# Rescheduling MLP weight loads and splits and the second FiLM coefficient products within the attention loop

A Trainium2 kernel in raw Bass, reviewed for correctness before it was run.

## The reference

~~~python
import numpy as np
import jax
import jax.numpy as jnp
def _softmax(x, axis=-1):
    return jax.nn.softmax(x, axis=axis)
def _gelu(x):
    return jax.nn.gelu(x, approximate=True)
def _silu(x):
    return jax.nn.silu(x)
def _sigmoid(x):
    return jax.nn.sigmoid(x)
def _layernorm(x, axis=-1, eps=1e-05):
    m = jnp.mean(x, axis=axis, keepdims=True)
    v = jnp.var(x, axis=axis, keepdims=True)
    return (x - m) / jnp.sqrt(v + eps)
def _scatter_add(tgt, idx, src, axis=0):
    return tgt.at[idx].add(src)
def _segment_sum(src, seg, n):
    return jax.ops.segment_sum(src, seg, n)
kernel_name = 'mk_cond_seq_d1_seqx_r4_b30a02'
def setup_inputs(seed: int=0):
    np.random.seed(seed)
    _w = jnp.asarray
    def _rec_inputs():
        import jax
        import jax.numpy as jnp
        _rk = jax.random.key(seed)
        x = 7.22e-05 + 1 * jax.random.normal(jax.random.fold_in(_rk, 1), (2, 1024, 256), jnp.float32)
        _lenS = 1024 - jax.random.randint(jax.random.fold_in(_rk, 7), (2,), 0, max(1, 1024 // 4) + 1, jnp.int32)
        _lenS2 = 1024 - jax.random.randint(jax.random.fold_in(_rk, 8), (2,), 0, max(1, 1024 // 4) + 1, jnp.int32)
        cond_1024 = 0.0061147 + 1.02565 * jax.random.normal(jax.random.fold_in(_rk, 11), (2, 256), jnp.float32)
        return (x, cond_1024)
    x, cond_1024 = _rec_inputs()
    def _L0_cond_setup():
        import jax, jax.numpy as jnp
        import numpy as np
        DIM = 256
        MLP_RATIO = 4
        EPS = 1e-06
        def rmsnorm(x, w):
            return x * jax.lax.rsqrt(jnp.mean(x * x, axis=-1, keepdims=True) + EPS) * w
        def film(x, cond, w, b):
            ss = cond @ w + b
            scale, shift = jnp.split(ss, 2, axis=-1)
            return x * (1.0 + scale[:, None, :]) + shift[:, None, :]
        key = jax.random.key(seed)
        ks = jax.random.split(key, 16)
        B, N, D = (4, 512, DIM)
        H = D * MLP_RATIO
        s = lambda fan_in: 1.0 / np.sqrt(fan_in)
        return {'x': jax.random.normal(ks[0], (B, N, D), jnp.float32), 'cond': jax.random.normal(ks[1], (B, D), jnp.float32), 'norm1_w': jnp.ones((D,), jnp.float32), 'film1_w': jax.random.normal(ks[2], (D, 2 * D), jnp.float32) * s(D), 'film1_b': jnp.zeros((2 * D,), jnp.float32), 'q_w': jax.random.normal(ks[3], (D, D), jnp.float32) * s(D), 'q_b': jnp.zeros((D,), jnp.float32), 'k_w': jax.random.normal(ks[4], (D, D), jnp.float32) * s(D), 'k_b': jnp.zeros((D,), jnp.float32), 'v_w': jax.random.normal(ks[5], (D, D), jnp.float32) * s(D), 'v_b': jnp.zeros((D,), jnp.float32), 'proj_w': jax.random.normal(ks[6], (D, D), jnp.float32) * s(D), 'proj_b': jnp.zeros((D,), jnp.float32), 'norm2_w': jnp.ones((D,), jnp.float32), 'film2_w': jax.random.normal(ks[7], (D, 2 * D), jnp.float32) * s(D), 'film2_b': jnp.zeros((2 * D,), jnp.float32), 'mlp_w1': jax.random.normal(ks[8], (D, H), jnp.float32) * s(D), 'mlp_b1': jnp.zeros((H,), jnp.float32), 'mlp_w2': jax.random.normal(ks[9], (H, D), jnp.float32) * s(H), 'mlp_b2': jnp.zeros((D,), jnp.float32)}
    _L0_cond_all = _L0_cond_setup()
    _L0_cond_in = {k: v for k, v in _L0_cond_all.items() if k in ('norm1_w', 'film1_w', 'film1_b', 'q_w', 'q_b', 'k_w', 'k_b', 'v_w', 'v_b', 'proj_w', 'proj_b', 'norm2_w', 'film2_w', 'film2_b', 'mlp_w1', 'mlp_b1', 'mlp_w2', 'mlp_b2')}
    del _L0_cond_all
    return {'x': x, 'cond_1024': cond_1024, 'L0_cond_norm1_w': _L0_cond_in['norm1_w'], 'L0_cond_film1_w': _L0_cond_in['film1_w'], 'L0_cond_film1_b': _L0_cond_in['film1_b'], 'L0_cond_q_w': _L0_cond_in['q_w'], 'L0_cond_q_b': _L0_cond_in['q_b'], 'L0_cond_k_w': _L0_cond_in['k_w'], 'L0_cond_k_b': _L0_cond_in['k_b'], 'L0_cond_v_w': _L0_cond_in['v_w'], 'L0_cond_v_b': _L0_cond_in['v_b'], 'L0_cond_proj_w': _L0_cond_in['proj_w'], 'L0_cond_proj_b': _L0_cond_in['proj_b'], 'L0_cond_norm2_w': _L0_cond_in['norm2_w'], 'L0_cond_film2_w': _L0_cond_in['film2_w'], 'L0_cond_film2_b': _L0_cond_in['film2_b'], 'L0_cond_mlp_w1': _L0_cond_in['mlp_w1'], 'L0_cond_mlp_b1': _L0_cond_in['mlp_b1'], 'L0_cond_mlp_w2': _L0_cond_in['mlp_w2'], 'L0_cond_mlp_b2': _L0_cond_in['mlp_b2']}
def reference(x, cond_1024, L0_cond_norm1_w, L0_cond_film1_w, L0_cond_film1_b, L0_cond_q_w, L0_cond_q_b, L0_cond_k_w, L0_cond_k_b, L0_cond_v_w, L0_cond_v_b, L0_cond_proj_w, L0_cond_proj_b, L0_cond_norm2_w, L0_cond_film2_w, L0_cond_film2_b, L0_cond_mlp_w1, L0_cond_mlp_b1, L0_cond_mlp_w2, L0_cond_mlp_b2):
    import jax
    import jax.numpy as jnp
    def _L0_cond_ref(x, cond, norm1_w, film1_w, film1_b, q_w, q_b, k_w, k_b, v_w, v_b, proj_w, proj_b, norm2_w, film2_w, film2_b, mlp_w1, mlp_b1, mlp_w2, mlp_b2):
        import jax, jax.numpy as jnp
        import numpy as np
        DIM = 256
        MLP_RATIO = 4
        EPS = 1e-06
        def rmsnorm(x, w):
            return x * jax.lax.rsqrt(jnp.mean(x * x, axis=-1, keepdims=True) + EPS) * w
        def film(x, cond, w, b):
            ss = cond @ w + b
            scale, shift = jnp.split(ss, 2, axis=-1)
            return x * (1.0 + scale[:, None, :]) + shift[:, None, :]
        B, N, D = x.shape
        x_in = x
        h = film(rmsnorm(x, norm1_w), cond, film1_w, film1_b)
        Q = h @ q_w + q_b
        K = h @ k_w + k_b
        V = h @ v_w + v_b
        scores = jnp.einsum('bnd,bmd->bnm', Q, K) * D ** (-0.5)
        attn = jax.nn.softmax(scores, axis=-1)
        out = jnp.einsum('bnm,bmd->bnd', attn, V)
        x = x_in + (out @ proj_w + proj_b)
        x_in = x
        h = film(rmsnorm(x, norm2_w), cond, film2_w, film2_b)
        h = jax.nn.gelu(h @ mlp_w1 + mlp_b1, approximate=False) @ mlp_w2 + mlp_b2
        return x_in + h
    x = _L0_cond_ref(x, cond_1024, L0_cond_norm1_w, L0_cond_film1_w, L0_cond_film1_b, L0_cond_q_w, L0_cond_q_b, L0_cond_k_w, L0_cond_k_b, L0_cond_v_w, L0_cond_v_b, L0_cond_proj_w, L0_cond_proj_b, L0_cond_norm2_w, L0_cond_film2_w, L0_cond_film2_b, L0_cond_mlp_w1, L0_cond_mlp_b1, L0_cond_mlp_w2, L0_cond_mlp_b2)
    return x
_drawn_inputs = setup_inputs
def setup_inputs(seed=0):
    import zlib
    import numpy as np
    out = dict(_drawn_inputs(seed))
    spreads = {'L0_cond_norm1_w': (1.0, 0.2),
     'L0_cond_film1_b': (0.0, 0.1),
     'L0_cond_q_b': (0.0, 0.1),
     'L0_cond_k_b': (0.0, 0.1),
     'L0_cond_v_b': (0.0, 0.1),
     'L0_cond_proj_b': (0.0, 0.1),
     'L0_cond_norm2_w': (1.0, 0.2),
     'L0_cond_film2_b': (0.0, 0.1),
     'L0_cond_mlp_b1': (0.0, 0.1),
     'L0_cond_mlp_b2': (0.0, 0.1)}
    factors = {}
    for name, (base, spread) in spreads.items():
        noise = np.random.default_rng([zlib.crc32(name.encode()), seed]).standard_normal(out[name].shape)
        drawn = base * np.exp(spread * noise) if base else spread * noise
        out[name] = jnp.asarray(drawn.astype(out[name].dtype))
    for name, factor in factors.items():
        out[name] = (out[name] * factor).astype(out[name].dtype)
    return out
~~~

## The kernel before

This version passed the check below.

Parts that the change does not touch are left out, as marked.

~~~python
from contextlib import ExitStack
import concourse.bass as bass
from concourse import mybir
F32 = mybir.dt.float32
F32R = mybir.dt.float32r
ALU = mybir.AluOpType
ACT = mybir.ActivationFunctionType
AX_X = mybir.AxisListType.X
ds = bass.ds
P = 128
HI, LO = 0, 1
PASSES = [(LO, HI), (HI, LO), (HI, HI)]
EPS = 1e-6
NORM, FB, VB, B1 = (0, 8), (2, 10), 6, 14
NVEC = 22
def film_block_kernel(nc, x, vectors, rows, qk_weights, vp_weights, k_w, film1_wT, film2_wT, out_bias,
                      mlp_w1, mlp_w2, out):
    B, N, D = x.shape
    H = mlp_w1.shape[2]
    DT = D // P
    HT = H // P
    KT = N // P
    TILES = B * KT
    GT = 4
    GW = GT * P
    GROUPS = TILES // GT
    SCALE = float(D) ** -0.5
    LAG = 4
    EARLY = 4
    Q = 32
    QT = P // Q
    VW = D + 2
    assert (B, D, GROUPS, TILES % 2, GW) == (2, 256, 4, 0, 512)
    KW = D + 2
    ctx = ExitStack()
    with ctx:
        def sb(name, shape, dt=F32):
            return ctx.enter_context(nc.sbuf_tensor(name, shape, dt))
        def sem(name):
            return ctx.enter_context(nc.semaphore(name))
        psum = ctx.enter_context(nc.psum_tensor("psum", [P, 8, 512], F32))
# ... lines 42 to 52 left out
        crossing = nc.dram_tensor("crossing", [TILES, P, N], F32)
        rows_crossing = nc.dram_tensor("rows_crossing", [GROUPS, P, GT * D], F32)
        xn = sb("xn", [P, GT, D])
        h_full = sb("h_full", [P, DT, GW])
        ident = sb("ident", [P, P])
        vcol = sb("vcol", [P, NVEC])
# ... lines 59 to 78 left out
        QK_END, VP_END = DT * (D + KW), at[0]
# ... lines 80 to 82 left out
        turned = [turned_even[:, :], raw[:, VP_END:VP_END + N]]
        w1_raw, w2_raw = raw[:, 0:DT * H], raw[:, 0:HT * D]
        turned_rows = raw[:, 0:GT * D]
        columns_first = raw[:, GT * D:2 * GT * D].rearrange("p (a d j n) -> p a d j n", a=QT, d=DT, j=GT)
        flat_probs = probs[:, :, :].rearrange("p a n -> p (a n)")
        bv_wide = flat_probs[:, 0:DT * P].rearrange("p (t n) -> p t n", t=DT)
        wk = flat_probs[:, 256:256 + DT * D].rearrange("p (t n) -> p t n", t=DT)
        bias_rows = flat_probs[:, 768:768 + 2 * D].rearrange("p (r n) -> p r n", n=D)
        gelu_full = flat_probs[:, 0:1024].rearrange("p (a n) -> p a n", a=2)
        gelu = G_all[:, :, :, :, :].rearrange("p t a d n -> p (t a d n)").rearrange(
            "p (m a n) -> p m a n", m=HT, a=2)
        flat_probsT = probsT[:, :, :, :, :].rearrange("p a s k n -> p (a s k n)")
        qk_w = flat_probsT[:, 0:2 * DT * D].rearrange("p (a t n) -> p a t n", a=2, t=DT)
        vp_w = flat_probsT[:, 2 * DT * D:2 * DT * (D + VW)].rearrange(
            "p (a t n) -> p a t n", a=2, t=DT)
        w1_flat = w1[:, :, :, :].rearrange("p a t n -> p a (t n)")
        w2_flat = w2[:, :, :, :].rearrange("p a t n -> p a (t n)")
        def bank(i, w=512):
            return psum[:, i, 0:w]
        vec_in, wvp_in, rows_in, w1_in = map(sem, ("vec_in", "wvp_in", "rows_in", "w1_in"))
        w2_in = [sem(f"w2_in{n}") for n in range(4)]
        wqk_in = [sem(f"wqk_in{e}") for e in range(DT)]
        film_in = [sem("film1_in"), sem("film2_in")]
        x_in = [sem(f"x_in{g}") for g in range(GROUPS)]
        x_half_in = sem("x_half_in")
        turned_out = sem("turned_out")
        keys_in = [sem("keys_in_even"), sem("keys_in_odd")]
        stored = sem("stored")
        rows_turned, rows_out, columns_in = sem("rows_turned"), sem("rows_out"), sem("columns_in")
        zeroed, ident_ready, ones_ready = sem("zeroed"), sem("ident_ready"), sem("ones_ready")
        k_in, wide_in, film_sums = sem("k_in"), sem("wide_in"), sem("film_sums")
        shift_ready, coef_ready = sem("shift_ready"), sem("coef_ready")
        qk_done, qk_hi, qk_ready = sem("qk_done"), sem("qk_hi"), sem("qk_ready")
        vp_done, vp_hi, vp_ready = sem("vp_done"), sem("vp_hi"), sem("vp_ready")
        bias_ready = sem("bias_ready")
        wide_ready, addrow_done, addrow_ready = sem("wide_ready"), sem("addrow_done"), sem("addrow_ready")
        mlp_hi, mlp_ready = sem("mlp_hi"), sem("mlp_ready")
        sq_done, mean_done, rstd_done, xn_done = map(sem, ("sq_done", "mean_done", "rstd_done", "xn_done"))
        dve_sq_done = sem("dve_sq_done")
        xT_done, h_done, h_hi, h_ready = sem("xT_done"), sem("h_done"), sem("h_hi"), sem("h_ready")
        G_done, G_hi, G_ready = sem("G_done"), sem("G_hi"), sem("G_ready")
        V_done, V_hi, V_ready = sem("V_done"), sem("V_hi"), sem("V_ready")
        scores_done, max_done, exp_bias_ready = map(sem, ("scores_done", "max_done", "exp_bias_ready"))
        exp_done, blocks_turned, probsT_hi, probsT_ready = map(
            sem, ("exp_done", "blocks_turned", "probsT_hi", "probsT_ready"))
        inv_done, attn_done, residual_ready, rows_done = map(
            sem, ("inv_done", "attn_done", "residual_ready", "rows_done"))
        key_terms, bias2_added, bias_scaled = map(sem, ("key_terms", "bias2_added", "bias_scaled"))
        hidden_done, gelu_done, gelu_ready, mlp_done = map(
            sem, ("hidden_done", "gelu_done", "gelu_ready", "mlp_done"))
        x_v = x.rearrange("b (p t) n -> p b t n", t=KT)
        out_v = out.rearrange("b (p t) n -> p b t n", t=KT)
        block = ctx.enter_context(nc.Block())
        @block.sync
        def _(sp):
            def load(dst, src, done):
                sp.dma_start(dst, src).then_inc(done, 16)
            def load_x(g):
                b, t = divmod(g * GT, KT)
                load(x_rows[:, g * GT:(g + 1) * GT, :], x_v[:, b, t:t + GT, :], x_in[g])
            load(x_rows[:, 0:GT // 2, :], x_v[:, 0, 0:GT // 2, :], x_half_in)
            load(x_rows[:, GT // 2:GT, :], x_v[:, 0, GT // 2:GT, :], x_in[0])
            for e in range(DT):
                load(qk_raw[:, e, :], qk_weights[:, e, :], wqk_in[e])
            load(vcol[:, :], vectors, vec_in)
            load(cond_rows[0], rows[0:B, :].partition_broadcast(P), wide_in)
            load(film_wT[0], film1_wT, film_in[0])
            load(raw[:, QK_END:VP_END], vp_weights, wvp_in)
            load_x(1)
            load(wk, k_w, k_in)
            load(bias_rows[:, :, :], rows[B:B + 2, :].partition_broadcast(P), k_in)
            load(add_row[:, :, :], out_bias.partition_broadcast(P), rows_in)
            load_x(2)
            load_x(3)
            load(film_wT[1], film2_wT, film_in[1])
            sp.wait_ge(addrow_done, 1)
            load(w1_raw.rearrange("p (t n) -> p t n", t=DT), mlp_w1, w1_in)
            sp.wait_ge(coef_ready, B)
            sp.wait_ge(xT_done, GROUPS)
            load(cond_rows[1], rows[0:B, :].partition_broadcast(P), wide_in)
            for t in range(TILES):
                if 5 <= t < 9:
                    sp.wait_ge(mlp_ready, t - 4)
                    load(w2_raw[:, (t - 5) * 512:(t - 4) * 512].rearrange("p (t n) -> p t n", n=D),
                         mlp_w2[:, (t - 5) * 2:(t - 4) * 2, :], w2_in[t - 5])
                sp.wait_ge(turned_out, 16 * (t + 1))
                if t >= 2:
                    sp.wait_ge(probsT_ready, t - 1)
                for q in range(QT):
                    sp.dma_start(
                        keys_first[q * Q:(q + 1) * Q, t % 2, :, :, :].rearrange("p a k n -> p a (k n)"),
                        crossing[t, :, q * KT * Q:(q + 1) * KT * Q].rearrange("(a p) n -> p a n", p=Q),
                    ).then_inc(keys_in[t % 2], 16)
            def cross_rows(g):
                sp.wait_ge(rows_turned, g)
                sp.dma_start(rows_crossing[g, :, :], turned_rows).then_inc(rows_out, 16)
                sp.wait_ge(rows_out, 16 * g)
                sp.wait_ge(h_done, DT * (GROUPS + g))
                for q in range(QT):
                    sp.dma_start(
                        columns_first[q * Q:(q + 1) * Q, :, :, :, :].rearrange("p a d j n -> p a (d j n)"),
                        rows_crossing[g, :, q * GT * DT * Q:(q + 1) * GT * DT * Q].rearrange("(a p) n -> p a n", p=Q),
                    ).then_inc(columns_in, 16)
            def store_rows(g):
                b, first = divmod(g * GT, KT)
                for j in range(0, GT, 2):
                    sp.wait_ge(rows_done, TILES + g * GT + j + 2)
                    sp.dma_start(out_v[:, b, first + j:first + j + 2, :],
                                 x_rows[:, g * GT + j:g * GT + j + 2, :]).then_inc(stored, 16)
            cross_rows(1)
            cross_rows(2)
            store_rows(0)
            cross_rows(3)
            for g in range(1, GROUPS):
                store_rows(g)
            sp.wait_ge(stored, 16 * TILES // 2)
        @block.gpsimd
        def _(pool):
            pool.memset(ident[:, :], 0.0).then_inc(zeroed, 1)
            pool.memset(power[:, :], -0.5).then_inc(ones_ready, 1)
            pool.wait_ge(zeroed, 1)
            pool.affine_select(out=ident[:, :], in_=ident[:, :], compare_op=ALU.not_equal, fill=1.0,
                               base=0, pattern=[[-1, P]], channel_multiplier=1).then_inc(ident_ready, 1)
            pool.wait_ge(ones_ready, 1)
            def inverse_rms(n):
                cols = ds(n * GT, GT)
                pool.wait_ge(sq_done, n + 1)
                if n < GROUPS:
                    pool.wait_ge(dve_sq_done, n + 1)
                pool.tensor_scalar(meansq[:, cols], sumsq[:, cols], 1.0 / D, EPS, ALU.mult, ALU.add
                                   ).then_inc(mean_done, 1)
                pool.wait_ge(mean_done, n + 1)
                pool.tensor_tensor(rstd[:, cols], meansq[:, cols], power[:, :], ALU.pow).then_inc(rstd_done, 1)
            def high_columns(n, g):
                for d in range(DT):
                    pool.wait_ge(h_done, n * DT + d + 1)
                    pool.tensor_scalar(hT[:, HI, d, g * GW:(g + 1) * GW], h_full[:, d, :], 1.0, 0.0, ALU.mult, ALU.add
                                       ).then_inc(h_hi, 1)
            def normed_rows(n, tiles):
                pool.wait_ge(rstd_done, n + 1)
                for j in tiles:
                    t = n * GT + j
                    pool.tensor_scalar(xn[:, j, :], x_rows[:, t, :], rstd[:, t:t + 1], 0.0, ALU.mult, ALU.add
                                       ).then_inc(xn_done, 1)
            inverse_rms(0)
            normed_rows(0, range(GT // 2, GT))
            pool.wait_ge(vec_in, 16)
            pool.wait_ge(ident_ready, 1)
            for d in range(DT):
                pool.tensor_scalar(bv_wide[:, d, :], ident[:, :], 0.0, vcol[:, VB + d:VB + d + 1], ALU.mult, ALU.add
                                   ).then_inc(wide_ready, 1)
            for g in range(1, GROUPS):
                if g > 2:
                    inverse_rms(g)
                high_columns(g - 1, g - 1)
                if g <= 2:
                    inverse_rms(g)
                pool.wait_ge(xT_done, g)
                normed_rows(g, range(GT if g > 1 else GT - 1))
            high_columns(GROUPS - 1, GROUPS - 1)
            def split_weights(src, dst, chunk, first):
                s = slice(chunk * 512, chunk * 512 + 512)
                pool.tensor_scalar(dst[:, HI, s], src[:, s], 1.0, 0.0, ALU.mult, ALU.add).then_inc(mlp_hi, 1)
                pool.wait_ge(mlp_hi, first + chunk + 1)
                pool.tensor_tensor(dst[:, LO, s], src[:, s], dst[:, HI, s].bitcast(F32), ALU.subtract
                                   ).then_inc(mlp_ready, 1)
            def second_bias(t):
                row = x_rows[:, ds(t, 1), :].rearrange("p t n -> p (t n)")
                pool.tensor_tensor(row, row, add_row[:, 1, :], ALU.add).then_inc(bias2_added, 1)
            pool.wait_ge(addrow_ready, 1)
            pool.wait_ge(xn_done, TILES)
            for t in range(TILES):
                pool.wait_ge(probsT_ready, t + 1)
                pool.tensor_tensor(x_rows[:, t, :], x_rows[:, t, :], add_row[:, 0, :], ALU.add
                                   ).then_inc(residual_ready, 1)
                if t == 0:
                    pool.wait_ge(w1_in, 16)
                if t < 4:
                    split_weights(w1_raw, w1_flat, t, 0)
                if 6 <= t < 10:
                    pool.wait_ge(w2_in[t - 6], 16)
                    split_weights(w2_raw, w2_flat, t - 6, 4)
                if t == 6:
                    inverse_rms(GROUPS)
                if 10 <= t < 10 + GT:
                    pool.wait_ge(xn_done, TILES + GT)
                    second_bias(t - 10)
                if t == 11:
                    high_columns(GROUPS, 0)
                if t == 13:
                    inverse_rms(GROUPS + 1)
            for g in range(1, GROUPS):
                if g > 1:
                    inverse_rms(g + GROUPS)
                pool.wait_ge(xn_done, TILES + GT * (g + 1))
                for j in range(GT):
                    second_bias(g * GT + j)
                high_columns(g + GROUPS, g)
        @block.scalar
        def _(act):
            def squares(g, tiles=GT):
                act.wait_ge(x_in[g] if g > 0 else x_half_in, 16)
                for j in range(tiles):
                    t = g * GT + j
                    last = act.activation(V_all[:, t, 0, :], x_rows[:, t, :], ACT.Square,
                                          accum_out=sumsq[:, t:t + 1])
                last.then_inc(sq_done, 1)
            def columns(n, which, b, first=0):
                act.wait_ge(xT_done, n + 1)
                for d in range(DT):
                    act.activation(h_full[:, d, :], bank(first + d), ACT.Identity, bias=coef[:, which, b, DT + d],
                                   scale=coef[:, which, b, d]).then_inc(h_done, 1)
            def high_G(g):
                for d in range(DT):
                    act.wait_ge(G_done, DT * g + d + 1)
                    act.activation(G_all[:, g * GT:(g + 1) * GT, HI, d, :],
                                   bank(2 + d).rearrange("p (t n) -> p t n", t=GT), ACT.Identity,
                                   bias=small[:, d:d + 1]).then_inc(G_hi, 1)
            def high_V(g, tiles=range(GT)):
                for j in tiles:
                    act.wait_ge(V_done, GT * g + j + 1)
                    act.copy(V_all[:, g * GT + j, HI, :], bank(4 + j, D)).then_inc(V_hi, 1)
            squares(0, GT // 2)
            for i in range(DT):
                act.wait_ge(qk_done, i + 1)
                act.activation(qk_w[:, HI, i, :], bank(4 + i, D), ACT.Copy, scale=SCALE).then_inc(qk_hi, 1)
                act.activation(vp_w[:, HI, i, D:VW], bank(4 + i)[:, D:VW], ACT.Copy, scale=SCALE).then_inc(qk_hi, 1)
            act.wait_ge(coef_ready, 1)
            columns(0, 0, slice(0, 1))
            squares(1, GT // 2)
            act.wait_ge(vp_done, 1)
            act.copy(vp_w[:, HI, :, 0:D], bank(6).rearrange("p (t n) -> p t n", t=DT)).then_inc(vp_hi, 1)
            squares(2, GT // 2)
            act.wait_ge(bias_scaled, 1)
            high_G(0)
            for g in range(1, GROUPS):
                act.wait_ge(h_ready, DT * g)
                act.wait_ge(coef_ready, g // 2 + 1)
                columns(g, 0, slice(g // 2, g // 2 + 1))
                high_V(g - 1)
                if g == 1:
                    squares(3, GT // 2)
                high_G(g)
            def exp(t):
                parity = t % 2
                act.wait_ge(exp_bias_ready, t + 1)
                if t >= 2:
                    act.wait_ge(blocks_turned, t - 1)
                act.activation(probs[:, parity, :], psum[:, 2 * parity:2 * parity + 2, :].rearrange("p a n -> p (a n)"),
                               ACT.Exp, bias=exp_bias[:, t:t + 1], scale=1.0,
                               accum_out=row_sum[:, t:t + 1]).then_inc(exp_done, 1)
            def crossed_hi(t):
                act.wait_ge(keys_in[t % 2], 16 * QT * (t // 2 + 1))
                if t == 0:
                    act.wait_ge(V_done, TILES)
                if t >= 2:
                    act.wait_ge(attn_done, t - 1)
                act.copy(probsT[:, t % 2, HI, :, :].rearrange("p k (a n) -> p k a n", n=Q),
                         keys_first[:, t % 2, :, :, :].rearrange("p a k n -> p k a n")).then_inc(probsT_hi, 1)
            def store_turned(t):
                act.wait_ge(blocks_turned, t + 1)
                if t >= 1:
                    act.wait_ge(turned_out, 16 * t)
                act.dma_start(crossing[t, :, :], turned[t % 2]).then_inc(turned_out, 16)
            def squares_after(g, tiles=range(GT), place=lambda j: xn[:, j, :]):
                act.wait_ge(rows_done, g * GT + GT)
                if g <= 1:
# ... lines 350 to 357 left out
            def columns_after(g):
# ... lines 359 to 361 left out
                else:
                    act.wait_ge(columns_in, 16 * QT * g)
                    for d in range(DT):
                        act.activation(h_full[:, d, :].rearrange("p (j a n) -> p j a n", j=GT, a=QT),
                                       columns_first[:, :, d, :, :].rearrange("p a j n -> p j a n"), ACT.Identity,
                                       bias=coef[:, 1, g // 2, DT + d:DT + d + 1],
                                       scale=coef[:, 1, g // 2, d:d + 1]).then_inc(h_done, 1)
            squares_place = [h_full[:, 0, D:2 * D], h_full[:, 1, 0:D], h_full[:, 1, D:2 * D], xn[:, GT - 1, :]]
            high_V(GROUPS - 1, range(2))
            for t in range(TILES):
                if t == 1 or t > LAG:
                    store_turned(t - 1)
                if t >= LAG - 1:
                    crossed_hi(t - LAG + 1)
                exp(t)
                if t == 0:
                    high_V(GROUPS - 1, range(2, GT))
                if 2 <= t <= LAG:
                    store_turned(t - 1)
                if t in (8, 9):
                    squares_after(0, (2 * t - 16, 2 * t - 15), lambda j: squares_place[j])
                if t == TILES - 2:
                    columns_after(0)
# ... lines 385 to 413 left out
        def _(dve):
            def film_products(f, b, place, parts=range(2 * DT)):
                for k in parts:
                    dve.tensor_tensor_reduce(place(b * 2 * DT + k), film_wT[f][:, k, :], cond_rows[f][:, b, :], 1.0, 0.0,
                                             ALU.mult, ALU.add, film_sum[:, f, b, k:k + 1]).then_inc(film_sums, 1)
            def coefficients(f, b):
                n = f * B + b + 1
                dve.wait_ge(film_sums, 2 * DT * n)
# ... lines 422 to 434 left out
            def turn_rows(g):
                dve.wait_ge(xn_done, TILES + GT * (g + 1))
                dve.wait_ge(mlp_ready, 8)
                if g > 1:
                    dve.wait_ge(rows_out, 16 * (g - 1))
# ... lines 440 to 447 left out
            def low_columns(n, tokens):
                for d in range(DT):
                    dve.wait_ge(h_hi, n * DT + (d + 1))
                    dve.tensor_tensor(hT[:, LO, d, tokens], h_full[:, d, :], hT[:, HI, d, tokens].bitcast(F32),
                                      ALU.subtract).then_inc(h_ready, 1)
            def g_place(part):
                return lambda n: G_all[:, n, part, :, :].rearrange("p t n -> p (t n)")
            squares(0)
            normed_rows(0, 0, range(GT // 2))
            dve.wait_ge(wide_in, 16)
            dve.wait_ge(film_in[0], 16)
            film_products(0, 0, g_place(LO))
            coefficients(0, 0)
            for i in range(DT):
                dve.wait_ge(qk_hi, 2 * i + 2)
# ... lines 463 to 475 left out
                              vp_w[:, HI, :, 0:D].bitcast(F32), ALU.subtract).then_inc(vp_ready, 1)
            dve.wait_ge(xT_done, 1)
            normed_rows(1, GT, range(GT - 1, GT))
            dve.wait_ge(addrow_done, 1)
            dve.wait_ge(rows_in, 16)
            dve.tensor_tensor(add_row[:, 0, :], bank(7, D), add_row[:, 0, :], ALU.add).then_inc(addrow_ready, 1)
            dve.wait_ge(bias_ready, DT + 1)
            dve.tensor_scalar(small[:, 0:DT + 1], small[:, 0:DT + 1], SCALE, None, ALU.mult).then_inc(bias_scaled, 1)
            dve.wait_ge(bias_scaled, 1)
            def low_G(g):
                for d in range(DT):
                    dve.wait_ge(G_hi, DT * g + d + 1)
                    dve.scalar_tensor_tensor(out=G_all[:, g * GT:(g + 1) * GT, LO, d, :],
                                             in0=bank(2 + d).rearrange("p (t n) -> p t n", t=GT),
                                             scalar=small[:, d:d + 1],
                                             in1=G_all[:, g * GT:(g + 1) * GT, HI, d, :].bitcast(F32),
                                             op0=ALU.add, op1=ALU.subtract).then_inc(G_ready, 1)
            def low_V(g, tiles=range(GT)):
                for j in tiles:
                    t = g * GT + j
                    dve.wait_ge(V_hi, t + 1)
                    dve.tensor_tensor(V_all[:, t, LO, :], bank(4 + j, D), V_all[:, t, HI, :].bitcast(F32),
                                      ALU.subtract).then_inc(V_ready, 1)
            def group_terms(g):
                dve.tensor_scalar(key_term[:, g * GT:(g + 1) * GT], psum[:, 4:8, D:D + 1].rearrange("p a n -> p (a n)"),
                                  small[:, 2:3], None, ALU.add).then_inc(key_terms, 1)
            def late_place(n):
                return V_all[:, TILES - GT + n % GT, LO, :]
            film_products(0, 1, late_place)
            coefficients(0, 1)
            squares(2)
            low_G(0)
            for g in range(1, GROUPS):
                low_columns(g, slice(g * GW, (g + 1) * GW))
                low_V(g - 1)
                group_terms(g - 1)
                if g == 1:
                    squares(3)
                low_G(g)
            def row_maximum(t):
                col, parity = slice(t, t + 1), t % 2
                dve.wait_ge(scores_done, t + 1)
                dve.reduce_max(row_max[:, col], psum[:, 2 * parity:2 * parity + 2, :].rearrange("p a n -> p (a n)"),
                               AX_X, negate=True).then_inc(max_done, 1)
                dve.wait_ge(max_done, t + 1)
                dve.tensor_scalar(exp_bias[:, col], row_max[:, col], key_term[:, col], key_term[:, col],
                                  ALU.subtract, ALU.add).then_inc(exp_bias_ready, 1)
            def turn_blocks(t):
                dve.wait_ge(exp_done, t + 1)
                if t >= 2:
                    dve.wait_ge(turned_out, 16 * (t - 1))
                dve.transpose(turned[t % 2].rearrange("p (q k n) -> p k q n", q=QT, k=KT),
                              probs[:, t % 2, :].rearrange("p (k q n) -> p k q n", k=KT, q=QT)
                              ).then_inc(blocks_turned, 1)
            def crossed_lo(t):
                dve.wait_ge(probsT_hi, t + 1)
                hi, lo = (probsT[:, t % 2, part, :, :].rearrange("p k (a n) -> p k a n", n=Q) for part in (HI, LO))
                dve.tensor_tensor(lo, keys_first[:, t % 2, :, :, :].rearrange("p a k n -> p k a n"),
                                  hi.bitcast(F32), ALU.subtract).then_inc(probsT_ready, 1)
            def add_attention(t):
                col = slice(t, t + 1)
                dve.wait_ge(attn_done, t + 1)
                dve.reciprocal(row_inv[:, col], row_sum[:, col]).then_inc(inv_done, 1)
                dve.wait_ge(inv_done, t + 1)
                dve.wait_ge(residual_ready, t + 1)
                dve.scalar_tensor_tensor(out=x_rows[:, t, :], in0=bank(6 + t % 2, D), scalar=row_inv[:, col],
                                         in1=x_rows[:, t, :], op0=ALU.mult, op1=ALU.add).then_inc(rows_done, 1)
            for t in range(TILES):
                row_maximum(t)
                if t == 0:
                    low_V(GROUPS - 1, range(2))
                    turn_blocks(0)
                    low_V(GROUPS - 1, range(2, GT))
                    group_terms(GROUPS - 1)
                if t >= LAG - 1:
                    crossed_lo(t - LAG + 1)
                if 2 <= t <= LAG:
                    turn_blocks(t - 1)
                if t >= LAG:
                    add_attention(t - LAG)
                if LAG <= t < LAG + 2 * DT * B:
                    b, k = divmod(t - LAG, 2 * DT)
                    if t == LAG:
                        dve.wait_ge(film_in[1], 16)
                        dve.wait_ge(wide_in, 32)
                    film_products(1, b, lambda n: h_full[:, 0, 0:D], (k,))
                    if k == 2 * DT - 1:
                        coefficients(1, b)
                if t in (TILES - 5, TILES - 4):
                    normed_rows(GROUPS, 0, range(2) if t == TILES - 5 else range(2, GT))
                if t == TILES - 1:
                    low_columns(GROUPS, slice(0, GW))
                if t >= LAG:
                    turn_blocks(t)
            crossed_lo(TILES - 3)
            add_attention(TILES - 4)
            def gelu_low(g, m):
                n = g * HT + m
                dve.wait_ge(gelu_done, n * 2 + 2)
                dve.tensor_tensor(gelu[:, m, LO, :], gelu_full[:, m % 2, :], gelu[:, m, HI, :].bitcast(F32),
                                  ALU.subtract).then_inc(gelu_ready, 1)
            gelu_low(0, 0)
            gelu_low(0, 1)
            crossed_lo(TILES - 2)
            add_attention(TILES - 3)
            gelu_low(0, 2)
            normed_rows(GROUPS + 1, GT)
            turn_rows(1)
            crossed_lo(TILES - 1)
            add_attention(TILES - 2)
            gelu_low(0, 3)
            add_attention(TILES - 1)
            def finished_rows(g):
                for j in range(GT):
                    dve.wait_ge(mlp_done, g * GT + (j + 1))
                    dve.wait_ge(bias2_added, g * GT + (j + 1))
                    row = x_rows[:, ds(g * GT + j, 1), :].rearrange("p t n -> p (t n)")
                    dve.tensor_tensor(row, bank(4 + j, D), row, ALU.add).then_inc(rows_done, 1)
            def mlp(g):
                for m in range(0 if g else EARLY, HT):
                    gelu_low(g, m)
                    if m == 0 and g + 1 < GROUPS:
                        normed_rows(g + (GROUPS + 1), g * GT + GT)
                        turn_rows(g + 1)
                    if m == 0:
                        finished_rows(g - 1)
                    if m == 6 and g + 1 < GROUPS:
                        low_columns(g + (GROUPS + 1), slice(g * GW + GW, g * GW + 2 * GW))
            for g in range(GROUPS):
                mlp(g)
            finished_rows(GROUPS - 1)
        @block.tensor
        def _(pe):
            def transpose_rows(n, first=0):
                pe.wait_ge(xn_done, n * GT + GT)
                for d in range(DT):
                    for j in range(GT):
                        last = pe.transpose(bank(first + d)[:, j * P:(j + 1) * P], xn[:, j, d * P:(d + 1) * P], ident[:, :])
                last.then_inc(xT_done, 1)
            def split_matmul(dst, stationary, moving, tiles):
                n = len(tiles) * len(PASSES)
                for a, b in PASSES:
                    for k in tiles:
                        n -= 1
                        last = pe.matmul(dst, stationary(a, k), moving(b, k),
                                         start=(n == len(tiles) * len(PASSES) - 1), stop=(n == 0))
                return last
            def project_g(g):
                if g > 0:
                    pe.wait_ge(G_ready, DT * g)
                s = slice(g * GW, (g + 1) * GW)
                pe.wait_ge(h_hi, DT * (g + 1))
                for j in range(DT):
                    for k in range(DT):
                        pe.matmul(bank(2 + j), qk_w[:, LO, k, j * P:(j + 1) * P], hT[:, HI, k, s],
                                  start=(k == 0), stop=False)
                pe.wait_ge(h_ready, DT * (g + 1))
                for j in range(DT):
                    for part in (LO, HI):
                        for k in range(DT):
                            last = pe.matmul(bank(2 + j), qk_w[:, HI, k, j * P:(j + 1) * P], hT[:, part, k, s],
                                             start=False, stop=(part == HI and k == DT - 1))
                    last.then_inc(G_done, 1)
            def project_v(g):
                for j in range(GT):
                    if g > 0:
                        pe.wait_ge(V_ready, GT * (g - 1) + j + 1)
                        if j == 0:
                            pe.wait_ge(key_terms, g)
                    t = g * GT + j
                    split_matmul(bank(4 + j, VW), lambda a, k: hT[:, a, k, t * P:(t + 1) * P],
                                 lambda b, k: vp_w[:, b, k, :], range(DT)).then_inc(V_done, 1)
            for e in range(DT):
                pe.wait_ge(wqk_in[e], 16)
# ... lines 650 to 666 left out
            def scores(t):
                if t >= 2:
                    pe.wait_ge(exp_done, t - 1)
                for half in range(2):
                    keys = slice(t // KT * N + half * 512, t // KT * N + half * 512 + 512)
                    last = split_matmul(bank(2 * (t % 2) + half), lambda a, k: G_all[:, t, a, k, :],
                                        lambda s, k: hT[:, s, k, keys], range(DT))
                last.then_inc(scores_done, 1)
            def attention(t):
# ... lines 676 to 703 left out
            for t in range(2, TILES):
                scores(t)
                if t >= LAG:
                    attention(t - LAG)
                if t == TILES - 3:
                    transpose_rows(GROUPS, 4)
            def hidden(g, m, before=True):
                n = g * HT + m
                if before:
                    pe.wait_ge(gelu_done, n * 2 - 2)
                split_matmul(bank(2 + m % 2), lambda a, k: w1[:, a, k, m * P:(m + 1) * P],
                             lambda b, k: hT[:, b, k, ds(g * GW, GW)], range(DT)).then_inc(hidden_done, 1)
            def project_hidden(g, m, before=True):
                pe.wait_ge(gelu_ready, g * HT + (m + 1))
# ... lines 718 to 735 left out
            attention(TILES - 4)
            pe.wait_ge(mlp_ready, 8)
            pe.wait_ge(h_ready, DT * (GROUPS + 1))
            pe.wait_ge(exp_done, TILES)
# ... lines 740 to 750 left out
def laid_out(x, cond_1024, **w):
# ... lines 752 to 760 left out
    return {
# ... lines 762 to 770 left out
        "mlp_w1": by_partition(w["mlp_w1"]),
        "mlp_w2": by_partition(w["mlp_w2"]),
    }
def kernel(**inputs):
# ... lines 775 to 779 left out
    for name, a in laid_out(**inputs).items():
        arrays[f"in_{name}_dram"] = a
        args.append(nc.dram_tensor(f"in_{name}_dram", a.shape, _mybir.dt.from_np(a.dtype), kind="ExternalInput").ap())
    shape = arrays["in_x_dram"].shape
    args.append(nc.dram_tensor("out_0_dram", shape, _mybir.dt.float32, kind="ExternalOutput").ap())
# ... lines 785 to 788 left out
~~~

## The change

The change spreads background work differently over the sixteen attention trips. GpSimd now splits the first MLP weight in trips 4 to 7 and the second in trips 10 to 13, and the sync queue loads the second weight in trips 9 to 12 to match. On VectorE the FiLM products for the second norm start one trip later. Batch 0 takes trips 5 to 8 and batch 1 is packed two per trip into trips 9 and 10, so all coefficients are ready by trip 10, before the post-attention rows are normalised.

~~~diff
--- before.py
+++ after.py
@@ -160,12 +160,12 @@
             sp.wait_ge(coef_ready, B)
             sp.wait_ge(xT_done, GROUPS)
             load(cond_rows[1], rows[0:B, :].partition_broadcast(P), wide_in)
             for t in range(TILES):
-                if 5 <= t < 9:
-                    sp.wait_ge(mlp_ready, t - 4)
-                    load(w2_raw[:, (t - 5) * 512:(t - 4) * 512].rearrange("p (t n) -> p t n", n=D),
-                         mlp_w2[:, (t - 5) * 2:(t - 4) * 2, :], w2_in[t - 5])
+                if 9 <= t < 13:
+                    sp.wait_ge(mlp_ready, t - 8)
+                    load(w2_raw[:, (t - 9) * 512:(t - 8) * 512].rearrange("p (t n) -> p t n", n=D),
+                         mlp_w2[:, (t - 9) * 2:(t - 8) * 2, :], w2_in[t - 9])
                 sp.wait_ge(turned_out, 16 * (t + 1))
                 if t >= 2:
                     sp.wait_ge(probsT_ready, t - 1)
                 for q in range(QT):
@@ -256,13 +256,13 @@
                 pool.tensor_tensor(x_rows[:, t, :], x_rows[:, t, :], add_row[:, 0, :], ALU.add
                                    ).then_inc(residual_ready, 1)
                 if t == 0:
                     pool.wait_ge(w1_in, 16)
-                if t < 4:
-                    split_weights(w1_raw, w1_flat, t, 0)
-                if 6 <= t < 10:
-                    pool.wait_ge(w2_in[t - 6], 16)
-                    split_weights(w2_raw, w2_flat, t - 6, 4)
+                if 4 <= t < 8:
+                    split_weights(w1_raw, w1_flat, t - 4, 0)
+                if 10 <= t < 14:
+                    pool.wait_ge(w2_in[t - 10], 16)
+                    split_weights(w2_raw, w2_flat, t - 10, 4)
                 if t == 6:
                     inverse_rms(GROUPS)
                 if 10 <= t < 10 + GT:
                     pool.wait_ge(xn_done, TILES + GT)
@@ -552,16 +552,19 @@
                 if 2 <= t <= LAG:
                     turn_blocks(t - 1)
                 if t >= LAG:
                     add_attention(t - LAG)
-                if LAG <= t < LAG + 2 * DT * B:
-                    b, k = divmod(t - LAG, 2 * DT)
-                    if t == LAG:
+                if 5 <= t < 9:
+                    if t == 5:
                         dve.wait_ge(film_in[1], 16)
                         dve.wait_ge(wide_in, 32)
-                    film_products(1, b, lambda n: h_full[:, 0, 0:D], (k,))
-                    if k == 2 * DT - 1:
-                        coefficients(1, b)
+                    film_products(1, 0, lambda n: h_full[:, 0, 0:D], (t - 5,))
+                    if t == 8:
+                        coefficients(1, 0)
+                if t in (9, 10):
+                    film_products(1, 1, lambda n: h_full[:, 0, 0:D], (2 * t - 18, 2 * t - 17))
+                    if t == 10:
+                        coefficients(1, 1)
                 if t in (TILES - 5, TILES - 4):
                     normed_rows(GROUPS, 0, range(2) if t == TILES - 5 else range(2, GT))
                 if t == TILES - 1:
                     low_columns(GROUPS, slice(0, GW))
~~~

## The check

The check is the build for the chip, then a run in the instruction-level simulator with its race detector on. The run must end, and the outputs must be finite and agree with the reference within bounds. The ways it can end:

A. it passes
B. a data race: two accesses to the same memory (SBUF, PSUM or DRAM) that nothing orders, a PSUM bank conflict among them
C. a semaphore race: a wait that different increments can meet, or an increment or clear that is not ordered with a wait and can change what the wait sees
D. deadlock or hang: instructions wait on each other for ever, whether the build finds the cycle, the simulator stops, or the run times out
E. NaN or inf turns up in an output or on the way
F. wrong values: finite, but they differ from the reference by more than the check allows
G. a read of memory that was never written or still holds another tile's data, or an access out of bounds
H. the build refuses the kernel: no space, an operand or instruction that the hardware rules do not allow, or a check of the builder such as low-precision accumulation
I. the chip stops the program with an error

## The review, before the run

**Raw weight buffer.** `w2_raw` overlays `w1_raw`. The load at SP trip t fills chunk t-9 after `sp.wait_ge(mlp_ready, t - 8)`. GpSimd raises `mlp_ready` to c+1 only after the LO subtract of w1 chunk c, so chunk c is free when overwritten. `turn_rows` also writes this space, after `mlp_ready` 8. The column reload follows through `rows_turned` and `rows_out`. Safe.

**Split counts.** w1 gives `mlp_ready` 1..4 in trips 4..7 and w2 gives 5..8 in trips 10..13. The `mlp_hi` waits (`first + chunk + 1`) still match. `w2_in[t - 10]` pairs with `w2_in[t - 9]` on the load side, and each semaphore is used once.

**Deadlock.**
- SP trip 12 needs `mlp_ready` 4, from GpSimd trip 7. That trip follows `inverse_rms(GROUPS)` in trip 6, which needs ACT's squares of trip 9 and `rows_done` 4 from VectorE trip 7. None of these needs key transfers 9 or later.
- GpSimd trip 11 stops in `high_columns(GROUPS, 0)` until ACT trip 14, so w2 chunks 2 and 3 now come after it. ACT trip 14 needs the transposes of PE trip 13, which need `xn_done` 20 from VectorE trip 12. None of these needs `mlp_ready` 8.
- PE waits for `mlp_ready` 8 only after `attention(TILES - 4)`. GpSimd trip 13 needs `crossed_lo(13)`, which VectorE issues before any `gelu_low`. Its ACT half needs `attn_done` 12, already supplied by the PE loop. The ACT tail is not shown, so a little doubt remains.

**FiLM counts.** Trips 5..8 issue parts 0..3 of batch 0. Trip 9 issues parts 0 and 1 of batch 1, and trip 10 issues parts 2 and 3. `film_sums` reaches 12 and 16, as `coefficients` expects. The sum columns `film_sum[:, f, b, k:k+1]` are distinct. `cond_rows[1]` appears to live in `xn`; its last read is in trip 10 and `coefficients(1, 1)` waits for it before `normed_rows` writes in trip 11.

**FiLM scratch: the least trusted place.** Each `tensor_tensor_reduce` also writes a 256-wide elementwise result to `place(...)`. For the second FiLM that is always `h_full[:, 0, 0:D]`; the lambda ignores its index.

Before the change there was one product per trip. Between two products VectorE ran `row_maximum`, whose `dve.wait_ge(max_done, t + 1)` waits on a VectorE instruction issued after the earlier product. That wait orders the two scratch writes. Trips 5 to 8 keep this property, and `coefficients(1, 0)` adds a `film_sums` wait before trip 9.

In trip 9, parts `(2 * t - 18, 2 * t - 17)` run back to back in the `for k in parts` loop. Both write all 256 columns of `h_full[:, 0, 0:D]`. The loop only increments `film_sums`; nothing waits between the two. Trip 10 repeats this with parts 2 and 3, and the wait in `coefficients(1, 1)` comes after both.

Program order alone does not show that the first write has finished. The Trainium skill's VectorE page says the drain between operations is a start gap, not a data-visibility fence. It demonstrates this for read-after-write, so write-after-write is an inference.

The rest of the kernel supports that inference. Every other run of discarded outputs takes distinct places, for example `g_place(LO)`, `late_place` with `n % GT`, `V_all[:, t, 0, :]` for the squares, and the four-entry `squares_place`, which even borrows `xn[:, GT - 1, :]`. One scratch would have done if unordered writes from the same engine were accepted.

The discarded data is never read, so values should stay right. The expected failure is a race report on two VectorE writes.

**Other users of h_full.** ACT's squares in trips 8 and 9 take other columns. `columns_after(0)` in trip 14 needs transposes of rows that VectorE normalised after the last product. Safe.

**Numerics, space and operands.** The arithmetic, shapes and allocations are unchanged.

Chances: A 0.21, B 0.72, C 0.01, D 0.03, E 0.005, F 0.01, G 0.005, H 0.005, I 0.005.

Forecast: B.

## The result

The version failed with a data race.

~~~text
RaceCondition: Single-core race (core 0)
WRITE(h_full) without proper synchronization with prior op WRITE(h_full) which is DVE instruction #147, but this WRITE is only synchronized with DVE instructions through #145.
Prior Instruction I-1045 : DVE TENSOR_TENSOR_REDUCE out=[dt.float32@h_full_set:[[1024, 128], [1, 256]], dt.float32@film_sum_set+12:[[16, 128], [1, 1]]] in=[dt.float32@raw_set+3076:[[4100, 128], [1, 256]], dt.float32@xn_set+256:[[1024, 128], [1, 256]], 0, 1] isa_opcode=174 verify=True op_name=TENSOR_TENSOR_REDUCE rd1_en=True subdim=0 shape=CustomDveShape.TTSS imm2=0.0 row=1 perf_max=0 stateful=False 
Current Instruction I-1046 : DVE TENSOR_TENSOR_REDUCE out=[dt.float32@h_full_set:[[1024, 128], [1, 256]], dt.float32@film_sum_set+13:[[16, 128], [1, 1]]] in=[dt.float32@raw_set+3332:[[4100, 128], [1, 256]], dt.float32@xn_set+256:[[1024, 128], [1, 256]], 0, 1] isa_opcode=174 verify=True op_name=TENSOR_TENSOR_REDUCE rd1_en=True subdim=0 shape=CustomDveShape.TTSS imm2=0.0 row=1 perf_max=0 stateful=False 
~~~

## The repair

A later version passed the same check. Against the failing version:

~~~diff
--- before.py
+++ after.py
@@ -555,19 +555,19 @@
                     add_attention(t - LAG)
                 if 5 <= t < 9:
                     if t == 5:
                         dve.wait_ge(film_in[1], 16)
                         dve.wait_ge(wide_in, 32)
                     film_products(1, 0, lambda n: h_full[:, 0, 0:D], (t - 5,))
                     if t == 8:
                         coefficients(1, 0)
                 if t in (9, 10):
-                    film_products(1, 1, lambda n: h_full[:, 0, 0:D], (2 * t - 18, 2 * t - 17))
+                    film_products(1, 1, lambda n: xn[:, 2, :] if n % 2 else h_full[:, 0, 0:D], (2 * t - 18, 2 * t - 17))
                     if t == 10:
                         coefficients(1, 1)
                 if t in (TILES - 5, TILES - 4):
                     normed_rows(GROUPS, 0, range(2) if t == TILES - 5 else range(2, GT))
                 if t == TILES - 1:
                     low_columns(GROUPS, slice(0, GW))
                 if t >= LAG:
                     turn_blocks(t)
             crossed_lo(TILES - 3)
~~~

## Why

The fault is in the line `film_products(1, 1, lambda n: h_full[:, 0, 0:D], (2 * t - 18, 2 * t - 17))`. Each `tensor_tensor_reduce` writes its sum to one column of `film_sum` and its elementwise product to `place(...)`. The lambda ignores `n`, so both parts of a trip write their products over the same 256 columns of `h_full`. Inside `for k in parts` there is only `.then_inc(film_sums, 1)` and no wait.

The message fits trip 9.

- `film_sum` is indexed by f, b and k. With two batches and four parts, f=1, b=1, k=0 is column 8 + 4 = 12, and k=1 is column 13. These are `film_sum_set+12` and `film_sum_set+13`.
- In trip 9, `(2 * t - 18, 2 * t - 17)` is (0, 1), so the pair is the first of the change's two pairs.
- The inputs agree: `raw_set+3076` and `raw_set+3332` differ by 256, one part of the transposed weight. Both products read the condition row at `xn_set+256`.

"Only synchronized with DVE instructions through #145" also counts out. Just before the products, `add_attention` issues a reciprocal, waits with `dve.wait_ge(inv_done, t + 1)`, and then issues the `scalar_tensor_tensor`. If only compute instructions are counted and the first product is #147, the `scalar_tensor_tensor` is #146 and the reciprocal is #145. The `inv_done` wait is the last VectorE wait on VectorE's own work before the second product, and it reaches no further than the reciprocal.

With one product per trip the gap was closed by accident of order. `row_maximum` of the next trip issues its `reduce_max` after the product and then executes `dve.wait_ge(max_done, t + 1)`. That wait covers everything VectorE issued up to the `reduce_max`, the earlier product included. Trips 5 to 8 of the new code still have this. Doubling up in trips 9 and 10 removed it within each pair.

The repair changes only the place: `xn[:, 2, :] if n % 2 else h_full[:, 0, 0:D]`. For batch 1, n is 4 + k. Trip 9 therefore uses `h_full` for n=4 and `xn` for n=5, and trip 10 does the same for n=6 and n=7. Between the trips, the `max_done` wait of `row_maximum(10)` covers the earlier pair, so the second use of each place is ordered.

The borrowed row is free. The message places the batch-1 condition row at `xn` columns 256 to 511, and row 2 begins at column 512. The squares borrow `xn[:, GT - 1, :]`, which is row 3. VectorE's wait on `wide_in` 32 follows, through the sync queue, the wait `sp.wait_ge(xT_done, GROUPS)`, so the first norm's transposes have finished with `xn`. The next writer of row 2 is `normed_rows` in trip 12, after `coefficients(1, 1)` has waited for `film_sums` 16.

This is a cure: the two unordered writes no longer share bytes. The shifted weight splits and the moved `w2` loads stand unchanged in the version that passed, and so does the one-product schedule of trips 5 to 8. They have nothing to do with the failure.

The tool stopped at the first pair. By the code, trip 10 has the same fault, but a report there is not run. A wait on `film_sums` 13 in trip 9 and 15 in trip 10, between the two products, should order them as well; that is not run.

## On a chip

Probably only the checker objects: in the lines shown nothing reads the discarded products, the sums go to separate columns, and the `film_sums` wait of 16 in `coefficients(1, 1)` comes before that space is used for anything but these products. This rests on the code. The Trainium skill's "VectorE: DVE Perf Modes" measures stale same-engine reads after a write without a semaphore, but says nothing of two writes to the same bytes.

## The review in hindsight

The review named the fault, the pair and the letter. The deciding step was to ask what had ordered the old scratch writes. It found the answer in `row_maximum`'s `dve.wait_ge(max_done, t + 1)`, and then saw that "parts `(2 * t - 18, 2 * t - 17)` run back to back" with nothing waiting between them. It did not take program order on one engine as completion, and it marked the step from read-after-write to write-after-write as an inference.

It supported that inference from the kernel itself. In the lines shown, other runs of discarded outputs take distinct places, as in `squares_place` and `late_place`.

Its reading that `cond_rows[1]` lives in `xn` is confirmed by `xn_set+256` in the message. Its deadlock and buffer arguments for the moved weight work agree with the repaired version, which keeps that schedule and passes. No real flaw shows.

## What to carry to other kernels

When two instances of an operation that were in separate loop trips are packed into one, look for the wait that used to fall between them, even a wait made for another purpose. Treat an output that nobody reads as a real write: two such VectorE writes to one scratch need between them a semaphore wait that covers the first or an explicit drain, or else separate places, even though both are on one engine. A completion increment on the first instruction orders nothing until something waits for it.
